# A change to a kernel

A Trainium2 kernel in raw Bass. Each change is traced through the code before it is run; then its result is given, and at the end why.

## The inputs

From the reference program:

~~~python
kernel_name = 'mk_gps_d1_gnn_r32_1caf4e'
~~~

The reference program's inputs, by name, type and shape:

~~~text
x: float32 [3125, 256]
src: int32 [50000]
dst: int32 [50000]
edge_attr_128: float32 [50000, 128]
L0_gnn_W_edge: float32 [128, 256]
L0_gnn_b_edge: float32 [256]
L0_gnn_W1: float32 [256, 256]
L0_gnn_b1: float32 [256]
L0_gnn_W2: float32 [256, 256]
L0_gnn_b2: float32 [256]
L0_gnn_eps: float32 []
L0_gnn_gamma: float32 [256]
L0_gnn_beta: float32 [256]
L0_mix_Wq: float32 [256, 256]
L0_mix_Wkv: float32 [512, 256]
L0_mix_Wproj: float32 [256, 256]
L0_mix_bproj: float32 [256]
L0_ffn_Wr: float32 [256, 8]
L0_ffn_br: float32 [8]
L0_ffn_ln_g: float32 [8, 256]
L0_ffn_ln_b: float32 [8, 256]
L0_ffn_W1: float32 [8, 256, 1024]
L0_ffn_b1: float32 [8, 1024]
L0_ffn_W2: float32 [8, 1024, 256]
L0_ffn_b2: float32 [8, 256]
~~~

## The kernel

This version passes the check below. Parts that the changes do not touch are left out, as marked.

~~~python
import concourse.bass as bass
from concourse import mybir
from contextlib import ExitStack
F32 = mybir.dt.float32
F32R = mybir.dt.float32r
I32 = mybir.dt.int32
ALU = mybir.AluOpType
ACT = mybir.ActivationFunctionType
AX = mybir.AxisListType
PE = mybir.EngineType.PE
DVE = mybir.EngineType.DVE
ACT_ENGINE = mybir.EngineType.Activation
POOL = mybir.EngineType.Pool
P = 128
NODES, DIM = 3125, 256
EDGES, EDGE_DIM = 50000, 128
EXPERTS, HIDDEN = 8, 1024
HEAD_DIM = 32
HALVES = DIM // P
TILE = 125
TILES = NODES // TILE
CHUNK_TILES = 5
CHUNKS = TILES // CHUNK_TILES
GT = 6
GROUP = GT * P
GROUPS = -(-EDGES // GROUP)
# ... lines 27 to 42 left out
W_COLS = HALVES * HIDDEN + HIDDEN // P * DIM
W_PIECE = 512
RAWS = 3
STORE_LAG = 6
# ... lines 47 to 57 stand in the diff
assert TAIL <= P and GROUPS % 2 == 0 and SLOTS <= LIST and YS == TOKS and MAIN % TOKS == 0 and MAIN % 2 == 0 and CHUNKS % 2 == 1 and 2 * (TILES + COL_CHUNKS) + 2 == GROUPS == SPLITS + 2
class Chain:
    def __init__(self, eng, sem, base=0):
        self.eng, self.sem, self.base, self.n = eng, sem, base, 0
# ... lines 62 to 65 left out
def build(nc, a, out):
    with ExitStack() as ctx:
        def sb(name, shape, dt=F32):
            return ctx.enter_context(nc.sbuf_tensor(name, shape, dt))
        def sem(name):
            return ctx.enter_context(nc.semaphore(name))
        node_table = nc.dram_tensor("node_table", [NODES, DIM], F32).ap()
# ... lines 73 to 79 left out
        xs = sb("xs", [P, TILES, DIM])
        work_offset = next_offset()
        work = sb("work", [P, 9216])
        wts_offset = next_offset()
        wts = sb("wts", [P, 10752])
        def view(t, lo, *dims):
            n = 1
            for d in dims:
                n *= d
            v = t[:, lo:lo + n]
            if len(dims) == 2:
                v = v.rearrange("p (a b) -> p a b", b=dims[1])
            if len(dims) == 3:
                v = v.rearrange("p (a b c) -> p a b c", b=dims[1], c=dims[2])
            return v
        ea = view(work, 0, 2, GT, EDGE_DIM)
        xg_work = view(work, 1536, 2, GT, DIM)
# ... lines 97 to 103 stand in the diff
        ob = view(work, 6400, 2, 2 * CHUNK_TILES, P)
        oa = view(work, 0, 2, 2 * CHUNK_TILES, P)
        rt = view(work, 0, 6, TILES, EXPERTS)
        oh = work[:, 5120:5120 + 4 * CHUNK_TILES * LIST].rearrange("p (u s t c) -> p u s t c", u=2, s=2, t=CHUNK_TILES)
        tok = view(work, 0, TOKS, DIM)
        xeT = view(work, 1024, 2, HALVES, P)
        hid = view(work, 1536, 2, HIDDEN)
        ys = view(work, 3584, YS, DIM)
        raw = [wts[:, u * W_PIECE:(u + 1) * W_PIECE] for u in range(RAWS)]
# ... lines 113 to 116 left out
        bias = view(wts, 5376, 2, HIDDEN + DIM)
# ... lines 118 to 130 left out
        rel = early[0:GROUPS, 1536:1536 + GROUP]
        src_i = early[0:GROUPS, 2304:2304 + GROUP].bitcast(I32)
        src_f = early[0:GROUPS, 3072:3072 + GROUP]
# ... lines 134 to 136 left out
        relT = sb("relT", [P, GROUPS, GT])
        srcT = sb("srcT", [P, GROUPS, GT], I32)
        idx_cur = sb("idx_cur", [P, GT], I32)
        base_row = sb("base_row", [1, P], I32)
        miss_i = sb("miss_i", [1, 1], I32)
        gstat = sb("gstat", [GROUPS, 4])
        w_edge = sb("w_edge", [P, DIM])
        eaT = sb("eaT", [P, 2, GT, P])
        w1 = sb("w1", [P, HALVES, DIM])
        w2_offset = next_offset()
        w2 = sb("w2", [P, HALVES, DIM])
# ... lines 148 to 151 left out
        wqT = sb("wqT", [P, HALVES, DIM])
        wkvT = sb("wkvT", [P, HALVES, 2 * DIM])
        wpT = sb("wpT", [P, HALVES, DIM])
# ... lines 155 to 160 left out
        b_edge = sb("b_edge", [P, DIM])
        cvec = sb("cvec", [P, 5, HALVES])
        B1, B2, GAMMA, BETA, BPROJ = range(5)
        eps1 = sb("eps1", [P, 1])
# ... lines 165 to 171 left out
        ident = sb("ident", [P, P])
# ... lines 173 to 175 left out
        st = sb("st", [P, TILES, 6])
        ln = sb("ln", [P, 8, TILES])
# ... lines 178 to 207 left out
        bank = [banks[:, i * 512:(i + 1) * 512] for i in range(8)]
        pair01 = banks[:, 0:2 * 512].rearrange("p (b c) -> p b c", b=2)
        eaT_out = pair01[:, :, 0:3 * P]
# ... lines 211 to 216 stand in the diff
        wc_sum = sem("wc_sum")
        wc_ready = sem("wc_ready")
        xw_done = sem("xw_done")
# ... lines 220 to 224 left out
        miss_known = sem("miss_known")
        small_in = sem("small_in")
        ids_in = sem("ids_in")
        pool_chain = sem("pool_chain")
# ... lines 229 to 240 stand in the diff
        tables_ready = sem("tables_ready")
        wT_ready = sem("wT_ready")
        wT_copied = sem("wT_copied")
# ... lines 244 to 252 left out
        onehot_ready = sem("onehot_ready")
# ... lines 254 to 298 left out
        x1_stored = [sem(f"x1_stored{c}") for c in range(CHUNKS)]
# ... lines 300 to 349 left out
        def node_rows(dram, sbuf, c):
            d = dram[c * CHUNK_TILES * TILE:(c + 1) * CHUNK_TILES * TILE, :].rearrange("(p t) d -> p (t d)", p=TILE)
            sbuf = sbuf.rearrange("p t d -> p (t d)")
            return [(d[0:DMA_ROWS], sbuf[0:DMA_ROWS]), (d[DMA_ROWS:TILE], sbuf[DMA_ROWS:TILE])]
        def load_edges(sp, g, n, u, fresh):
            if not fresh:
                sp.wait_ge(eaT_ps, n - 1)
            rows = a["edge_attr_128"][bass.ds(g * GROUP, GROUP), :].rearrange("(p j) d -> p (j d)", j=GT)
            sp.dma_start(ea[:, u].rearrange("p j d -> p (j d)"), rows).then_inc(ea_in[u], 16)
        def load_tail(sp, n, u):
            sp.wait_ge(eaT_ps, n - 1)
            sp.dma_start(ea[0:TAIL, u, 0], a["edge_attr_128"][(GROUPS - 1) * GROUP:EDGES, :]).then_inc(ea_in[u], 16)
# ... lines 362 to 378 left out
        def embed_tail(pe, n, u):
            pe.wait_ge(eaT_ready, n + 1)
            pe.wait_ge(sums_done, PAIRS * n)
            nc.tensor.matmul(bank[2][:, 0:DIM], eaT[:, u, 0], w_edge[:], start=True, stop=True).then_inc(e_ready, PAIRS)
# ... lines 383 to 404 left out
        def copy_window(act, n):
            act.wait_ge(agg_ready, n + 1)
            act.wait_ge(agg_T, n)
            nc.scalar.copy(agg, bank[5][:, 0:DIM]).then_inc(agg_copied, 1)
        def copy_edges(act, n, u, fresh, alone=0):
# ... lines 410 to 412 left out
            nc.scalar.copy(eaT[:, u].rearrange("p (b k) c -> p b (k c)", b=2), eaT_out).then_inc(eaT_ready, 1)
        def copy_tail(act, n, u):
            act.wait_ge(eaT_ps, n + 1)
            act.wait_ge(e_ready, PAIRS * (n - 1))
            nc.scalar.copy(eaT[:, u, 0], eaT_out[:, 0, 0:P]).then_inc(eaT_ready, 1)
# ... lines 418 to 429 left out
        def mark_from_psum(dve, g, u):
            dve.wait_ge(mx_ctx, g // 2)
            nc.vector.tensor_tensor(onehot[:, u], numbers.unsqueeze(1).to_broadcast([P, GT, P]),
                                    relT[:, g].unsqueeze(2).to_broadcast([P, GT, P]), ALU.is_equal).then_inc(onehot_ready, 1)
# ... lines 434 to 436 left out
        def add_tail(dve, n, r, b, u):
            dve.wait_ge(e_ready, PAIRS * (n + 1))
            dve.wait_ge(xg_in[b][0], 32 * r + 16)
            nc.vector.tensor_tensor(msg[:, u, 0], bank[2][:, 0:DIM], xg[b][:, 0], ALU.add).then_inc(sums_done, PAIRS)
        def add_nodes(dve, n, r, b, u):
            for q in range(PAIRS):
                dve.wait_ge(e_ready, PAIRS * n + q + 1)
                dve.wait_ge(xg_in[b][q], 32 * (r + 1))
                nc.vector.tensor_tensor(msg[:, u, 2 * q:2 * q + 2],
                                        bank[2 + q][:].rearrange("p (k c) -> p k c", k=2),
                                        xg[b][:, 2 * q:2 * q + 2], ALU.add).then_inc(sums_done, 1)
        def add_window(dve, n, start, mixed, fresh=False):
# ... lines 449 to 453 left out
            nc.vector.tensor_tensor(w, bank[5][:, DIM:2 * DIM].rearrange("p (h c) -> p h c", h=HALVES),
                                    w, ALU.add).then_inc(agg_read, 1)
# ... lines 456 to 473 left out
        def store_split(sp, i):
            e, lo = i // W_PIECES, i % W_PIECES * W_PIECE
            sp.wait_ge(raw_low, i + 1)
            sp.dma_start(split_table[e, :, lo:lo + W_PIECE], raw_hi[i % RAWS][:].bitcast(F32)).then_inc(split_stored[i % RAWS], 16)
            sp.dma_start(split_table[e, :, W_COLS + lo:W_COLS + lo + W_PIECE], raw_lo[i % RAWS][:].bitcast(F32)).then_inc(split_stored[i % RAWS], 16)
        def round_high(act, i):
# ... lines 480 to 482 left out
            nc.scalar.copy(raw_hi[i % RAWS][:], raw[i % RAWS]).then_inc(raw_high, 1)
        def round_low(dve, i):
# ... lines 485 to 487 left out
            nc.vector.tensor_tensor(raw_lo[i % RAWS][:], raw[i % RAWS], raw_hi[i % RAWS][:].bitcast(F32), ALU.subtract
# ... lines 489 to 491 left out
        def load_biases(sp, e):
            sp.dma_start(bias[:, e % 2, 0:HIDDEN], a["L0_ffn_b1"][e].partition_broadcast(P)).then_inc(bias_in[e % 2], 16)
            sp.dma_start(bias[:, e % 2, HIDDEN:HIDDEN + DIM], a["L0_ffn_b2"][e].partition_broadcast(P)).then_inc(bias_in[e % 2], 16)
        @block.sync
        def _(sp):
            def load_x(c):
                for d, s in node_rows(a["x"], xs[:, c * CHUNK_TILES:(c + 1) * CHUNK_TILES], c):
                    sp.dma_start(s, d).then_inc(x_in[c], 16)
            load_x(0)
            sp.wait_ge(ids_memset, 2)
            for name, t in (("dst", dst_i), ("src", src_i)):
                v = a[name]
# ... lines 504 to 525 stand in the diff
            for t, name in ((ln_g, "L0_ffn_ln_g"), (ln_b, "L0_ffn_ln_b")):
# ... lines 527 to 536 stand in the diff
                load_edges(sp, n, n, n % 2, False)
                with nc.allow_non_contiguous_dma(reason="small columns of constants"):
                    for s, d in loads[2 * (n - 2):2 * (n - 1)]:
# ... lines 540 to 545 left out
                if 0 <= c < CHUNKS:
                    for d, s in node_rows(a["x"], xs[:, c * CHUNK_TILES:(c + 1) * CHUNK_TILES], c):
# ... lines 548 to 553 left out
            sp.wait_ge(miss_known, 1)
# ... lines 555 to 580 left out
            sp.wait_ge(y_sum, CHUNKS - 1)
# ... lines 582 to 586 left out
            def weights_there(e):
                sp.wait_ge(bias_in[e % 2], 32 * (e // 2 + 1))
                sp.wait_ge(w_in[e % 2], 16 * (e // 2 + 1))
                sp.sem_inc(w_ready, 1)
            sp.wait_ge(tk_stored, 32 * CHUNKS)
# ... lines 592 to 609 left out
        def _(pool):
            step = Chain(pool, pool_chain)
            nc.gpsimd.iota(iota_i[:], pattern=[[1, P]], base=0, channel_multiplier=0).then_inc(consts_made, 1)
            nc.gpsimd.iota(part_i[:], pattern=[[1, 1]], base=0, channel_multiplier=1).then_inc(consts_made, 1)
            nc.gpsimd.iota(tokid_i[:].rearrange("p (c k) -> p c k", c=CHUNKS), pattern=[[CHUNK_TILES * TILE, CHUNKS], [1, CHUNK_TILES]], base=0,
                           channel_multiplier=CHUNK_TILES).then_inc(consts_made, 1)
            step(nc.gpsimd.memset(ident[:], 0.0))
            nc.gpsimd.affine_select(out=ident[:], in_=ident[:], compare_op=ALU.not_equal, fill=1.0, base=0,
                                    pattern=[[-1, P]], channel_multiplier=1).then_inc(consts_made, 1)
            nc.gpsimd.memset(ones[:], 1.0).then_inc(consts_made, 1)
            nc.gpsimd.memset(wc_rows[:], 0.0).then_inc(consts_made, 1)
            pool.wait_ge(consts_made, 6)
            nc.gpsimd.tensor_copy(turn_route[:, 0:P], ident[:]).then_inc(consts_made, 1)
            nc.gpsimd.tensor_copy(turn_route[:, P + HALVES * EXPERTS:], ident[:]).then_inc(consts_made, 1)
            step(nc.gpsimd.memset(below[:], 1.0))
            nc.gpsimd.affine_select(out=below[:], in_=below[:], compare_op=ALU.is_gt, fill=0.0, base=0,
                                    pattern=[[1, P]], channel_multiplier=-1).then_inc(consts_made, 1)
            step(nc.gpsimd.memset(blocks[:], 0.0))
            for b in range(P // HEAD_DIM):
                s = slice(b * HEAD_DIM, (b + 1) * HEAD_DIM)
                step(nc.gpsimd.memset(blocks[s, s], 1.0))
# ... lines 631 to 640 stand in the diff
                    pool.wait_ge(sums_done, PAIRS * (n - NB + 1))
                for j in range(tiles):
                    pool.indirect_dma_start(out=xg[n % NB][0:rows, j], out_offset=None, in_=node_table,
                                            in_offset=bass.IndirectOffsetOnAxis(ap=srcT[0:rows, n, j:j + 1], axis=0)
                                            ).then_inc(xg_in[n % NB][j // 2], 16)
            pool.wait_ge(miss_known, 1)
            again = pool.value_load(miss_i[0:1, 0:1], min_val=0, max_val=1)
            with pool.If(again > 0):
                with pool.Fori(0, WINDOWS) as w:
                    with pool.Fori(0, GROUPS) as g:
# ... lines 651 to 654 left out
                        nc.gpsimd.tensor_copy(idx_cur[:], srcT[:, bass.ds(g, 1)].rearrange("p a j -> p (a j)")
                                              ).then_inc(idx_ready, 1)
                        pool.wait_ge(idx_ready, m + 1)
                        pool.sem_inc(pool_passed, 1)
# ... lines 659 to 664 left out
            for c in range(1, CHUNKS):
                pool.wait_ge(y_relu, 2 * c + 2)
                nc.gpsimd.tensor_tensor(y_cur[c], y_cur[c], qT[:, :, c * CHUNK_TILES * TILE:(c + 1) * CHUNK_TILES * TILE],
                                        ALU.add).then_inc(y_sum, 1)
            pool.wait_ge(tk_stored, 32 * CHUNKS)
# ... lines 670 to 672 left out
            def fetch(j, r, u, fresh):
# ... lines 674 to 678 left out
                pool.sem_inc(pool_passed, 1)
# ... lines 680 to 682 left out
            def put(j, u, b, fresh=False):
# ... lines 684 to 688 left out
                pool.sem_inc(pool_passed, 1)
                pool.indirect_dma_start(out=out, out_offset=bass.IndirectOffsetOnAxis(ap=rowc[:, u:u + 1], axis=0),
                                        in_=ys[:, b], in_offset=None, bounds_check=NODES - 1, oob_is_err=False,
                                        compute_op=ALU.add).then_inc(acc_in, 16)
# ... lines 693 to 713 left out
        def _(pe):
            pe.wait_ge(consts_made, 12)
            def keep_busy(b, n):
# ... lines 717 to 728 stand in the diff
                if c == 0:
                    pe.wait_ge(wc_ready, 2)
                pe.wait_ge(xT_copied, 3 * c + 3)
                lo = c * CHUNK_TILES * TILE
                for j, (a0, n) in enumerate(((0, SPLIT), (SPLIT, CHUNK_TILES - SPLIT))):
                    first = XROWS - EXPERTS - (j * CHUNKS + c) * EXPERTS
                    for h in range(HALVES):
                        last = nc.tensor.matmul(bank[7][0:XROWS, 0:n * TILE], wc_rows[:, h, first:first + XROWS],
# ... lines 737 to 776 stand in the diff
                if t == 0:
                    pe.wait_ge(miss_known, 1)
                else:
                    pe.wait_ge(mx_qT, t)
                for k in range(HALVES):
                    last = nc.tensor.matmul(bank[6][0:TILE, :], qT[:, k, t * TILE:(t + 1) * TILE], wkvT[:, k], start=(k == 0), stop=(k == 1))
                last.then_inc(mx_kv, 1)
            def mix_q(t):
                pe.wait_ge(mx_kv_out, 3 * t + 3)
                pe.wait_ge(mx_k, t + 1)
                for o in range(HALVES):
                    for k in range(HALVES):
                        last = nc.tensor.matmul(bank[6][:, o * P:o * P + TILE], wqT[:, k, o * P:(o + 1) * P],
# ... lines 790 to 830 left out
                        last = nc.tensor.matmul(bank[6 + o][:, 0:COLS], attn_w[:, h, o * P:(o + 1) * P], qn[:, h],
                                                start=(h == 0), stop=(h == 1))
                    last.then_inc(ao_ps, 1)
# ... lines 834 to 840 stand in the diff
                if n + 1 < GROUPS:
                    transpose_group(n + 1)
                if n < GROUPS - 1:
                    embed_edges(pe, n, n % 2, n == 0)
                else:
                    embed_tail(pe, n, n % 2)
# ... lines 847 to 852 stand in the diff
                    aggregate(pe, n - 1, (n - 1) % 2, n == 1)
                if n < 2 * TILES:
                    if n % 2 == 0:
# ... lines 856 to 869 left out
            with pe.If(again > 0):
# ... lines 871 to 873 left out
                nc.tensor.transpose(bank[4][:, GT * GROUPS:(GT + 1) * GROUPS], rel[:, 0:P], ident[0:GROUPS, 0:GROUPS]).then_inc(pass_T, 1)
# ... lines 875 to 994 left out
            def slot_down(j, e, fresh):
# ... lines 996 to 1001 left out
                for k in range(HIDDEN // P):
                    if k % 4 == 0:
                        pe.wait_ge(hidT_low, 2 * j + k // 4 + 1)
                    lo = HALVES * HIDDEN + k * DIM
# ... lines 1006 to 1039 left out
            second = pe.value_load(more_i[0:1, 0:1], min_val=0, max_val=1)
            with pe.If(second > 0):
                slots(MAIN, SLOTS - MAIN)
            with pe.Else():
# ... lines 1044 to 1062 stand in the diff
                act.wait_ge(xT_ps, c + 1)
# ... lines 1064 to 1085 stand in the diff
                if t >= 1:
                    act.wait_ge(mx_k, t)
                    act.wait_ge(mx_ctx, t)
                nc.scalar.activation(ek[0:TILE], bank[6][0:TILE, 0:DIM], ACT.Exp).then_inc(mx_kv_out, 1)
                nc.scalar.activation(bank[6][0:TILE, 0:DIM], bank[6][0:TILE, 0:DIM], ACT.Relu).then_inc(mx_kv_out, 1)
                nc.scalar.copy(v_t[0:TILE, :, 0:P], bank[6][0:TILE, DIM:2 * DIM].rearrange("p (h c) -> p h c", h=HALVES)
# ... lines 1092 to 1102 left out
            def copy_attn_w():
                act.wait_ge(attn_w_ps, 2)
                nc.scalar.copy(attn_w[:], bank[7][:].rearrange("p (h c) -> p h c", h=2)).then_inc(attn_w_copied, 1)
# ... lines 1106 to 1116 left out
                                         bias=cvec[:, BPROJ, o:o + 1]).then_inc(ao_ready, 1)
            def copy_group(n):
                if n < GROUPS - 1:
# ... lines 1120 to 1131 stand in the diff
                    else:
                        mix_q(n // 2 - 1)
                if n == DEN0:
# ... lines 1135 to 1150 left out
                if n == 4:
                    act.wait_ge(weights_in, WEIGHT_DMAS * 16)
                    nc.scalar.copy(w1_hi[:], w1[:]).then_inc(w12_high, 1)
                if n == 6:
                    nc.scalar.copy(w2_hi[:], w2[:]).then_inc(w12_high, 1)
# ... lines 1156 to 1166 left out
            def high_h(c, u):
# ... lines 1168 to 1171 left out
                nc.scalar.copy(h_hi[:, u], hT[:, :, c * COLS:(c + 1) * COLS]).then_inc(h_high, 1)
# ... lines 1173 to 1195 left out
            nc.scalar.activation(bns[:, 1], bns[:, 0], ACT.Sqrt).then_inc(bn_sd, 1)
# ... lines 1197 to 1202 left out
            nc.scalar.activation(ln[0:TILE, 6:8], ln[0:TILE, 2:4], ACT.Sqrt).then_inc(l2_sd, 1)
# ... lines 1204 to 1228 left out
            act.wait_ge(tk_ready, CHUNKS)
# ... lines 1230 to 1242 left out
            def slot_high(j, u, fresh):
# ... lines 1244 to 1246 left out
                nc.scalar.copy(xeT_hi[:, u], xeT[:, u]).then_inc(xe_hi, 1)
# ... lines 1248 to 1279 left out
        def _(dve):
            step = Chain(dve, dve_chain)
            def moments_to_ln(chain, t, n):
                s = st[0:TILE, bass.ds(t, n)].rearrange("p t s -> p s t")
                L = ln[0:TILE, :, bass.ds(t, n)]
                chain(nc.vector.tensor_tensor(L[:, 0], s[:, 1], s[:, 4], ALU.subtract))
                chain(nc.vector.tensor_tensor(L[:, 1], s[:, 1], s[:, 4], ALU.add))
                chain(nc.vector.tensor_tensor(L[:, 0], L[:, 0], L[:, 0], ALU.mult))
                chain(nc.vector.tensor_tensor(L[:, 2], s[:, 2], s[:, 5], ALU.add))
                chain(nc.vector.scalar_tensor_tensor(out=L[:, 2], in0=L[:, 2], scalar=4.0 / DIM, in1=L[:, 0],
                                                     op0=ALU.mult, op1=ALU.add))
# ... lines 1291 to 1349 stand in the diff
            step(nc.vector.scalar_tensor_tensor(out=span, in0=dst_f, scalar=float(FAR), in1=rel,
                                                op0=ALU.is_lt, op1=ALU.mult))
            nc.vector.tensor_reduce(gstat[:, 1:2], span, AX.X, ALU.max).then_inc(top_ready, 1)
            dve.wait_ge(top_T, 1)
            step(nc.vector.tensor_reduce(gstat[0:1, 3:4], bank[6][0:1, 0:GROUPS], AX.X, ALU.max))
            nc.vector.tensor_scalar(miss_i[:], gstat[0:1, 3:4], float(WINDOW), None, ALU.is_ge).then_inc(miss_known, 1)
            dve.wait_ge(miss_known, 1)
            def mix_h(t):
# ... lines 1358 to 1360 left out
                nc.vector.scalar_tensor_tensor(out=w, in0=qT[:, :, t * TILE:(t + 1) * TILE], scalar=eps1[:], in1=w,
                                               op0=ALU.mult, op1=ALU.add).then_inc(mx_h, 1)
            def h_group(n):
                if n % 2 == 0 and n < 2 * TILES:
                    if n // 2 % CHUNK_TILES == 0:
                        dve.wait_ge(xT_copied, 3 * (n // 2 // CHUNK_TILES + 1))
                    mix_h(n // 2)
            def mix_k(t):
# ... lines 1369 to 1371 left out
                nc.vector.scalar_tensor_tensor(out=k_t[0:TILE], in0=ek[0:TILE], scalar=1.0, in1=bank[6][0:TILE, 0:DIM],
                                               op0=ALU.min, op1=ALU.add).then_inc(mx_k, 1)
            def mix_q(t):
                dve.wait_ge(mx_q_out, 2 * t + 2)
                nc.vector.scalar_tensor_tensor(out=qT[:, :, t * TILE:(t + 1) * TILE], in0=eq[:], scalar=1.0, in1=by_half(bank[6]),
                                               op0=ALU.min, op1=ALU.add).then_inc(mx_qT, 1)
            def mask_context():
                dve.wait_ge(mx_ctx, TILES)
                for h in range(HALVES):
                    c = bank[7][:, h * (P + 2):h * (P + 2) + P + 1]
                    nc.vector.tensor_tensor(ctx_m[:, h], c[:, 0:P], blocks[:], ALU.mult).then_inc(ctx_masked, 1)
# ... lines 1383 to 1389 left out
            def attn_norm(c):
# ... lines 1391 to 1393 left out
                nc.vector.scalar_tensor_tensor(out=qn, in0=dinv[:, c % 2], scalar=1e6,
                                               in1=qT[:, :, c * COLS:(c + 1) * COLS],
                                               op0=ALU.min, op1=ALU.mult).then_inc(qn_ready, 1)
            def windows_from(g):
                return nc.values_load_multi_w_load_instructions(base_row[0:1, g:g + GT], engines=(DVE,), min_val=0,
# ... lines 1399 to 1401 left out
            for n in range(GROUPS):
                if n + 1 < GROUPS:
                    h_group(n + 1)
                last = n == GROUPS - 1
                if n >= 2:
                    add_window(dve, n - 2, starts[(n - 2) % GT], mixed_by(n + 1), n == 2)
                if n >= 2:
                    dve.wait_ge(agg_ready, n - 1)
                if last:
                    mark_tail(dve, n % 2)
                elif n < 2 or n > 2 * TILES:
                    mark_window(dve, n, n % 2)
                else:
                    if n == 2:
# ... lines 1416 to 1435 left out
                if n == 5:
                    dve.wait_ge(w12_high, 1)
                    nc.vector.tensor_tensor(w1_lo[:], w1[:], w1_hi[:].bitcast(F32), ALU.subtract).then_inc(w12_low, 1)
                if n == 7:
                    dve.wait_ge(w12_high, 2)
                    nc.vector.tensor_tensor(w2_lo[:], w2[:], w2_hi[:].bitcast(F32), ALU.subtract).then_inc(w12_low, 1)
# ... lines 1442 to 1449 left out
            with dve.If(again > 0):
                nc.vector.tensor_scalar(rel, rel, float(WINDOW), None, ALU.is_ge).then_inc(pass_tables, 1)
                dve.wait_ge(pass_tables, 1)
                nc.vector.scalar_tensor_tensor(out=rel, in0=dst_f, scalar=float(4 * FAR), in1=rel,
                                               op0=ALU.add, op1=ALU.mult).then_inc(pass_tables, 1)
                dve.wait_ge(pass_tables, 2)
                nc.vector.tensor_scalar(rel, rel, float(4 * FAR), None, ALU.subtract).then_inc(pass_tables, 1)
# ... lines 1457 to 1461 left out
                nc.vector.memset(relT[:, GROUPS - 1], -4.0 * FAR).then_inc(pass_tables, 1)
# ... lines 1463 to 1465 left out
                with dve.Fori(0, WINDOWS) as w:
                    dve.wait_ge(pass_done, w + 1)
                    dve.sem_inc(pass_begun, 1)
# ... lines 1469 to 1473 left out
                    nc.vector.tensor_scalar(relT[:], relT[:], float(WINDOW), None, ALU.subtract).then_inc(pass_done, 1)
# ... lines 1475 to 1514 left out
            nc.vector.tensor_scalar(bns[:, 0], mv[:, :, 1], LN_EPS, None, ALU.add).then_inc(bn_step, 1)
# ... lines 1516 to 1519 left out
            nc.vector.tensor_tensor(bns[:, 3], cvec[:, BETA], bns[:, 0], ALU.subtract).then_inc(bn_step, 1)
            dve.wait_ge(x_again, 32 * CHUNKS)
# ... lines 1522 to 1536 left out
            nc.vector.tensor_tensor(y_cur[0], y_cur[0], qT[:, :, 0:CHUNK_TILES * TILE], ALU.add).then_inc(y_first, 1)
            for c in range(CHUNKS):
                for b, m in enumerate((2, 2, 1)):
# ... lines 1540 to 1544 left out
                    nc.vector.tensor_tensor(rows, turned, rows, ALU.add).then_inc(x1_ready, 1)
# ... lines 1546 to 1552 left out
            dve.wait_ge(x1_stats, CHUNKS)
            L = [ln[0:TILE, k] for k in range(8)]
# ... lines 1555 to 1558 left out
            nc.vector.tensor_scalar(L[3], L[3], LN_EPS, None, ALU.add).then_inc(l2_step, 1)
# ... lines 1560 to 1562 left out
            dve.wait_ge(lg_added, 3 * CHUNKS)
# ... lines 1564 to 1566 left out
            nc.vector.scalar_tensor_tensor(out=L[5], in0=L[1], scalar=-0.5, in1=L[4],
                                           op0=ALU.mult, op1=ALU.mult).then_inc(l2_step, 1)
# ... lines 1569 to 1572 left out
            for s, src in ((0, lg), (1, R[:, 3])):
# ... lines 1574 to 1577 left out
                if s == 1:
                    nc.vector.tensor_tensor(S[:, 2], S[:, 1], S[:, 0], ALU.subtract).then_inc(gate_in, 1)
# ... lines 1580 to 1583 left out
            nc.vector.tensor_tensor(R[:, 2], R[:, 0], R[:, 1], ALU.add).then_inc(cnt_ready, 1)
# ... lines 1585 to 1605 left out
            nc.vector.tensor_tensor(S[:, 5], S[:, 3], S[:, 4], ALU.mult).then_inc(gate_ready, 1)
# ... lines 1607 to 1643 left out
            dve.wait_ge(list_step, CHUNKS)
# ... lines 1645 to 1659 left out
            def slot_bias(j, u, e, fresh):
                for c in range(2):
# ... lines 1662 to 1665 left out
                    nc.vector.tensor_tensor(hid[:, u, c * 512:(c + 1) * 512], bank[1 + c][:], b1, ALU.add).then_inc(hid_b, 1)
            def slot_copy(j, fresh):
                for c in range(2):
# ... lines 1669 to 1671 left out
                    nc.vector.tensor_tensor(hidT_lo[:, 4 * c:4 * c + 4], bank[3 + c][:].rearrange("p (k c) -> p k c", k=4),
                                            hidT_hi[:, 4 * c:4 * c + 4].bitcast(F32), ALU.subtract).then_inc(hidT_low, 1)
# ... lines 1674 to 1731 left out
~~~

## The check

Each version is built for the chip and then run in the instruction-level simulator with its race detector on. The run must end, and the outputs must be finite and agree with the reference within bounds. A version can fail by a data race, a semaphore race, a deadlock, NaN or inf, wrong values, a read of memory that it has not written, or a refusal by the build. The simulator fills memory that was never written with NaN and refuses most reads of bytes that still belong to an earlier tile. The race detector takes semaphore waits and drains, with what follows from them, as order. Queue order serves between TensorE's matmuls and transposes, except in the row-tile case below; on another engine it does not order a compute instruction's write after an earlier compute instruction's read, whatever the distance. It also counts as data races, when nothing orders them, two engines on one PSUM bank and 32-partition quadrant, reads included; two matmuls from different row tiles of one tiling mode into one bank and quadrant; and two Pool instructions in which different Q7 cores both read or both write the same 16 partitions, the cores being counted from each operand's start partition. A wait on an engine's compute instruction covers its earlier compute instructions. Most reads of SBUF or PSUM bytes last written under another tensor's name are refused, padding included.

## Change 1, to the kernel above

~~~diff
--- before.py
+++ after.py
@@ -47,11 +47,11 @@
 W_PIECES = W_COLS // W_PIECE
 SPLITS = EXPERTS * W_PIECES
 CONST_DMAS = 10
-WEIGHT_DMAS = 7
+WEIGHT_DMAS = 5
 SPLIT = 3
 XROWS = 2 * CHUNKS * EXPERTS
-STAGES = 4
-LEAD = ((0,), (1, 2), (3, 4))
+ROUNDS = ((0, 1), (1, 2), (2, 3), (3, 5))
+BY_POOL = 3
 FAR = 8192
 LN_EPS = 1e-5
 DMA_ROWS = 112
@@ -97,7 +97,7 @@
         xg = [xg_work[:, 0], xg_work[:, 1]]
         msg = view(work, 4608, 2, GT, DIM)
         onehot = view(work, 7680, 2, GT, P)
-        table_stage = view(work, 1536, STAGES * CHUNK_TILES, DIM).rearrange("p (u t) d -> p u t d", u=STAGES)
+        table_stage = [view(t, o, CHUNK_TILES, DIM) for t, o in ((work, 1536), (work, 2816), (work, 4096), (work, 5376), (wts, 0))]
         w_natural = view(work, 7168, 8, DIM)
         z1 = view(work, 0, 2, HALVES, COLS)
         y_cur = [view(work, o, HALVES, CHUNK_TILES * TILE) for o in (0, 1250, 5120, 6370, 7620)]
@@ -211,6 +211,7 @@
         numbers = bank[7][:, 3 * P:4 * P]
         x_in = [sem(f"x_in{c}") for c in range(CHUNKS)]
         consts_in = sem("consts_in")
+        w_edge_in = sem("w_edge_in")
         weights_in = sem("weights_in")
         xT_ps = sem("xT_ps")
         xT_copied = sem("xT_copied")
@@ -229,12 +230,15 @@
         pool_passed = sem("pool_passed")
         consts_made = sem("consts_made")
         dve_chain = sem("dve_chain")
+        stats_ready = sem("stats_ready")
         var_ready = sem("var_ready")
         sd_ready = sem("sd_ready")
         ln_ready = sem("ln_ready")
         xn_ready = sem("xn_ready")
-        rows_ready = sem("rows_ready")
-        rows_stored = [sem(f"rows_stored{i}") for i in range(STAGES)]
+        xn_last = sem("xn_last")
+        rows_pool = sem("rows_pool")
+        rows_dve = sem("rows_dve")
+        rows_stored = sem("rows_stored")
         ids_memset = sem("ids_memset")
         rel_ready = sem("rel_ready")
         ids_T = sem("ids_T")
@@ -504,22 +508,9 @@
                 full = (GROUPS - 1) * GROUP
                 sp.dma_start(t[0:GROUPS - 1], v[0:full].rearrange("(g e) -> g e", e=GROUP)).then_inc(ids_in, 16)
                 sp.dma_start(t[GROUPS - 1:GROUPS, 0:TAIL], v[full:EDGES].unsqueeze(0)).then_inc(ids_in, 16)
-            load_x(2)
+            load_x(3)
             load_x(4)
-            weights = [
-                (w_natural[:, 0:2], a["L0_mix_Wq"].rearrange("(r p) c -> p r c", p=P)),
-                (w_natural[:, 2:6], a["L0_mix_Wkv"].rearrange("(r p) c -> p r c", p=P)),
-                (w_natural[:, 6:8], a["L0_mix_Wproj"].rearrange("(r p) c -> p r c", p=P)),
-                (w_edge[:], a["L0_gnn_W_edge"]),
-                (w1[:], a["L0_gnn_W1"].rearrange("(k p) c -> p k c", p=P)),
-                (w2[:], a["L0_gnn_W2"].rearrange("(k p) c -> p k c", p=P)),
-                (eps1[:], a["L0_gnn_eps"].partition_broadcast(P)),
-            ]
-            assert len(weights) == WEIGHT_DMAS
-            for s, d in weights:
-                sp.dma_start(s, d).then_inc(weights_in, 16)
             load_edges(sp, 0, 0, 0, True)
-            load_edges(sp, 1, 1, 1, True)
             loads = [(br[:], a["L0_ffn_br"].partition_broadcast(P))]
             for n, name in enumerate(("L0_gnn_b1", "L0_gnn_b2", "L0_gnn_gamma", "L0_gnn_beta", "L0_mix_bproj")):
                 loads.append((cvec[:, n], a[name].rearrange("(h p) -> p h", p=P)))
@@ -527,10 +518,18 @@
                 for h in range(HALVES):
                     loads.append((t[:, :, h], a[name][:, h * P:(h + 1) * P].rearrange("e p -> p e")))
             assert len(loads) == CONST_DMAS
-            for c in range(CHUNKS):
-                sp.wait_ge(rows_ready, c + 1)
-                for d, s in node_rows(node_table, table_stage[:, c % STAGES], c):
-                    sp.dma_start(d, s).then_inc(rows_stored[c % STAGES], 16)
+            for c, ready, n in ((0, rows_pool, 1), (1, rows_pool, 2), (4, rows_dve, 1), (2, rows_pool, 3), (3, rows_dve, 2)):
+                sp.wait_ge(ready, n)
+                for d, s in node_rows(node_table, table_stage[c], c):
+                    sp.dma_start(d, s).then_inc(rows_stored, 16)
+            sp.dma_start(w_edge[:], a["L0_gnn_W_edge"]).then_inc(w_edge_in, 16)
+            sp.dma_start(w_natural[:, 2:6], a["L0_mix_Wkv"].rearrange("(r p) c -> p r c", p=P)).then_inc(weights_in, 16)
+            load_edges(sp, 1, 1, 1, True)
+            sp.dma_start(w_natural[:, 0:2], a["L0_mix_Wq"].rearrange("(r p) c -> p r c", p=P)).then_inc(weights_in, 16)
+            sp.dma_start(w_natural[:, 6:8], a["L0_mix_Wproj"].rearrange("(r p) c -> p r c", p=P)).then_inc(weights_in, 16)
+            sp.dma_start(w1[:], a["L0_gnn_W1"].rearrange("(k p) c -> p k c", p=P)).then_inc(weights_in, 16)
+            sp.dma_start(w2[:], a["L0_gnn_W2"].rearrange("(k p) c -> p k c", p=P)).then_inc(weights_in, 16)
+            sp.wait_ge(rows_stored, 32 * CHUNKS)
             for i in range(RAWS):
                 load_raw(sp, i)
             for n in range(2, GROUPS - 1):
@@ -631,10 +630,35 @@
             nc.gpsimd.memset(tiny[:], 1e-30).then_inc(consts_made, 1)
             nc.gpsimd.memset(qT[:, :, NODES:NODES_PAD], 0.0).then_inc(consts_made, 1)
             nc.gpsimd.memset(v_t[:], 1.0).then_inc(consts_made, 1)
+            def moments(r):
+                lo, hi = ROUNDS[r]
+                pool.wait_ge(stats_ready, r + 1)
+                v = st[0:TILE, lo * CHUNK_TILES:hi * CHUNK_TILES].rearrange("p t s -> p s t")
+                L = ln[0:TILE, :, lo * CHUNK_TILES:hi * CHUNK_TILES]
+                step(nc.gpsimd.tensor_tensor(L[:, 0], v[:, 1], v[:, 4], ALU.subtract))
+                step(nc.gpsimd.tensor_tensor(L[:, 1], v[:, 1], v[:, 4], ALU.add))
+                step(nc.gpsimd.tensor_tensor(L[:, 0], L[:, 0], L[:, 0], ALU.mult))
+                step(nc.gpsimd.tensor_tensor(L[:, 2], v[:, 2], v[:, 5], ALU.add))
+                step(nc.gpsimd.tensor_scalar(L[:, 2], L[:, 2], 1.0 / DIM, LN_EPS, ALU.mult, ALU.add))
+                step(nc.gpsimd.tensor_scalar(L[:, 0], L[:, 0], 0.25, None, ALU.mult))
+                step(nc.gpsimd.tensor_tensor(L[:, 2], L[:, 2], L[:, 0], ALU.add))
+                pool.sem_inc(var_ready, 1)
+            def add_bias(c):
+                if c == 0:
+                    pool.wait_ge(small_in, 48)
+                pool.wait_ge(xn_ready, CHUNK_TILES * (c + 1))
+                nc.gpsimd.tensor_tensor(table_stage[c][0:TILE], xs[0:TILE, c * CHUNK_TILES:(c + 1) * CHUNK_TILES],
+                                        b_edge[0:TILE].unsqueeze(1).to_broadcast([TILE, CHUNK_TILES, DIM]), ALU.add
+                                        ).then_inc(rows_pool, 1)
+            for r in range(3):
+                moments(r)
+            add_bias(0)
+            moments(3)
+            for c in range(1, BY_POOL):
+                add_bias(c)
             nc.gpsimd.memset(hT[:], 0.0).then_inc(h_zero, 1)
-            for u in range(STAGES):
-                pool.wait_ge(rows_stored[u], 32 * len(range(u, CHUNKS, STAGES)))
-            pool.wait_ge(tables_ready, 5)
+            pool.wait_ge(rows_stored, 32 * CHUNKS)
+            pool.wait_ge(tables_ready, 2)
             for n in range(GROUPS):
                 rows, tiles = (P, GT) if n < GROUPS - 1 else (TAIL, 1)
                 if n >= NB:
@@ -717,12 +741,19 @@
                 for i in range(n):
                     nc.tensor.matmul(bank[b][:, 0:P], ones[:], ones[:], start=True, stop=True)
             def x_transpose(c):
-                pe.wait_ge(xn_ready, CHUNK_TILES * (c + 1))
-                pe.wait_ge(xT_copied, 3 * c)
+                if c < CHUNKS - 1:
+                    pe.wait_ge(xn_ready, CHUNK_TILES * (c + 1))
+                else:
+                    pe.wait_ge(xn_last, CHUNK_TILES)
+                if c == 1:
+                    pe.wait_ge(wc_ready, 1)
+                    pe.wait_ge(tables_ready, 2)
+                if c >= 2:
+                    pe.wait_ge(xT_copied, 3 * (c - 1))
                 for k in range(CHUNK_TILES):
                     for h in range(HALVES):
                         o = ((k % 2) * HALVES + h) * TILE
-                        last = nc.tensor.transpose(bank[k // 2][:, o:o + TILE],
+                        last = nc.tensor.transpose(bank[3 * (c % 2) + k // 2][:, o:o + TILE],
                                                    xs[0:TILE, c * CHUNK_TILES + k, h * P:(h + 1) * P], ident[0:TILE, 0:TILE])
                 last.then_inc(xT_ps, 1)
             def x_route(c):
@@ -737,40 +768,46 @@
                                                 qT[:, h, lo + a0 * TILE:lo + (a0 + n) * TILE], start=(c == 0 and j == 0 and h == 0),
                                                 stop=(c == CHUNKS - 1), skip_group_check=True)
                 last.then_inc(xw_done, 1)
-            pe.wait_ge(small_in, 32)
+            pe.wait_ge(small_in, 48)
             for k in range(HALVES):
                 last = nc.tensor.matmul(bank[3][:, 0:EXPERTS], ones[:], wr[:, k], start=(k == 0), stop=(k == 1))
             last.then_inc(wc_sum, 1)
             keep_busy(0, 16)
             pe.wait_ge(rel_ready, 1)
-            nc.tensor.transpose(bank[6][0:1, 0:GROUPS], gstat[:, 0:1], ident[0:GROUPS, 0:GROUPS])
-            for j in range(GT):
-                nc.tensor.transpose(bank[4][:, j * GROUPS:(j + 1) * GROUPS], rel[:, j:GROUP:GT], ident[0:GROUPS, 0:GROUPS])
-            nc.tensor.transpose(bank[4][:, GT * GROUPS:(GT + 1) * GROUPS], rel[:, 0:P], ident[0:GROUPS, 0:GROUPS])
             for j in range(GT):
                 nc.tensor.transpose(bank[5][:, j * GROUPS:(j + 1) * GROUPS], src_f[:, j:GROUP:GT], ident[0:GROUPS, 0:GROUPS])
             nc.tensor.transpose(bank[5][:, GT * GROUPS:(GT + 1) * GROUPS], src_f[:, 0:P], ident[0:GROUPS, 0:GROUPS]).then_inc(ids_T, 1)
             x_transpose(0)
+            x_transpose(1)
             x_route(0)
-            x_transpose(1)
             x_transpose(2)
             x_route(1)
-            pe.wait_ge(weights_in, WEIGHT_DMAS * 16)
-            pe.wait_ge(tables_ready, 5)
-            for rb in range(8):
-                for k in range(HALVES):
-                    if rb < 2:
-                        o = bank[3][:, k * 256 + rb * P:k * 256 + (rb + 1) * P]
-                    elif rb < 6:
-                        o = bank[4 + k][:, (rb - 2) * P:(rb - 1) * P]
-                    else:
-                        o = bank[6][:, k * 256 + (rb - 6) * P:k * 256 + (rb - 5) * P]
-                    last = nc.tensor.transpose(o, w_natural[:, rb, k * P:(k + 1) * P], ident[:])
-            last.then_inc(wT_ready, 1)
             x_transpose(3)
             x_route(2)
             x_transpose(4)
             x_route(3)
+            pe.wait_ge(xT_copied, 3 * (CHUNKS - 1))
+            pe.wait_ge(rel_ready, 2)
+            nc.tensor.transpose(bank[5][0:1, 0:GROUPS], gstat[:, 0:1], ident[0:GROUPS, 0:GROUPS])
+            for j in range(GT):
+                nc.tensor.transpose(bank[6][:, j * GROUPS:(j + 1) * GROUPS], rel[:, j:GROUP:GT], ident[0:GROUPS, 0:GROUPS])
+            nc.tensor.transpose(bank[6][:, GT * GROUPS:(GT + 1) * GROUPS], rel[:, 0:P], ident[0:GROUPS, 0:GROUPS]).then_inc(ids_T, 1)
+            def turn_weights():
+                pe.wait_ge(weights_in, WEIGHT_DMAS * 16)
+                pe.wait_ge(miss_known, 1)
+                for rb in range(2, 6):
+                    for k in range(HALVES):
+                        last = nc.tensor.transpose(bank[5 + k][:, (rb - 2) * P:(rb - 1) * P], w_natural[:, rb, k * P:(k + 1) * P],
+                                                   ident[:])
+                last.then_inc(wT_ready, 1)
+                pe.wait_ge(wT_copied, 2)
+                for rb in range(2):
+                    for i in range(2):
+                        for k in range(HALVES):
+                            last = nc.tensor.transpose(bank[5 + i][:, k * 256 + rb * P:k * 256 + (rb + 1) * P],
+                                                       w_natural[:, 6 * i + rb, k * P:(k + 1) * P], ident[:])
+                last.then_inc(wT_ready, 1)
+                pe.wait_ge(wT_copied, 4)
             def transpose_group(n):
                 transpose_edges(pe, n, n // 2, n % 2, n == 0, GT if n < GROUPS - 1 else 1).then_inc(eaT_ps, 1)
             def mix_kv(t):
@@ -834,7 +871,7 @@
             pe.wait_ge(xT_copied, 3 * CHUNKS)
             transpose_group(0)
             x_route(4)
-            pe.wait_ge(wT_copied, 4)
+            pe.wait_ge(w_edge_in, 16)
             for n in range(GROUPS):
                 if n >= 2:
                     turn_window(pe, n - 2)
@@ -847,6 +884,7 @@
                 if n == 0:
                     pe.wait_ge(top_ready, 1)
                     nc.tensor.transpose(bank[6][0:1, 0:GROUPS], gstat[:, 1:2], ident[0:GROUPS, 0:GROUPS]).then_inc(top_T, 1)
+                    turn_weights()
                 if n == DEN0:
                     attn_weights()
                 if n >= 1:
@@ -1044,19 +1082,21 @@
                 pe.nop()
         @block.scalar
         def _(act):
+            for c in (1, 2):
+                for d, s in node_rows(a["x"], xs[:, c * CHUNK_TILES:(c + 1) * CHUNK_TILES], c):
+                    act.dma_start(s, d).then_inc(x_in[c], 16)
             act.dma_start(b_edge[:], a["L0_gnn_b_edge"].partition_broadcast(P)).then_inc(small_in, 16)
             with nc.allow_non_contiguous_dma(reason="small columns of constants"):
                 act.dma_start(wr[:], a["L0_ffn_Wr"].rearrange("(k p) e -> p k e", p=P)).then_inc(small_in, 16)
-            for c in (1, 3):
-                for d, s in node_rows(a["x"], xs[:, c * CHUNK_TILES:(c + 1) * CHUNK_TILES], c):
-                    act.dma_start(s, d).then_inc(x_in[c], 16)
-            act.wait_ge(consts_made, 12)
-            def normalise_x(r, chunks):
-                lo, hi = chunks[0] * CHUNK_TILES, (chunks[-1] + 1) * CHUNK_TILES
+            act.dma_start(eps1[:], a["L0_gnn_eps"].partition_broadcast(P)).then_inc(small_in, 16)
+            nc.scalar.preload_act_table(ACT.Sqrt)
+            def normalise_x(r):
+                lo, hi = ROUNDS[r]
+                tiles = slice(lo * CHUNK_TILES, hi * CHUNK_TILES)
                 act.wait_ge(var_ready, r + 1)
-                nc.scalar.activation(ln[0:TILE, 3, lo:hi], ln[0:TILE, 2, lo:hi], ACT.Sqrt).then_inc(sd_ready, 1)
+                nc.scalar.activation(ln[0:TILE, 3, tiles], ln[0:TILE, 2, tiles], ACT.Sqrt).then_inc(sd_ready, 1)
                 act.wait_ge(ln_ready, r + 1)
-                for t in range(lo, hi):
+                for t in range(lo * CHUNK_TILES, (lo + 1) * CHUNK_TILES):
                     nc.scalar.activation(xs[0:TILE, t], xs[0:TILE, t], ACT.Identity, bias=ln[0:TILE, 5, t:t + 1],
                                          scale=ln[0:TILE, 4, t:t + 1]).then_inc(xn_ready, 1)
             def copy_xT(c):
@@ -1064,22 +1104,15 @@
                 for b, m in enumerate((2, 2, 1)):
                     t = c * CHUNK_TILES + 2 * b
                     nc.scalar.copy(qT[:, :, t * TILE:(t + m) * TILE].rearrange("p h (m c) -> p h m c", m=m),
-                                   bank[b][:, 0:m * HALVES * TILE].rearrange("p (m h c) -> p h m c", m=m, h=HALVES)
+                                   bank[3 * (c % 2) + b][:, 0:m * HALVES * TILE].rearrange("p (m h c) -> p h m c", m=m, h=HALVES)
                                    ).then_inc(xT_copied, 1)
-            normalise_x(0, LEAD[0])
+            for r in range(3):
+                normalise_x(r)
             copy_xT(0)
-            normalise_x(1, LEAD[1])
-            copy_xT(1)
-            normalise_x(2, LEAD[2])
-            copy_xT(2)
-            act.wait_ge(wT_ready, 1)
-            nc.scalar.copy(wqT[:], bank[3][:].rearrange("p (k c) -> p k c", k=2)).then_inc(wT_copied, 1)
-            for k in range(2):
-                nc.scalar.copy(wkvT[:, k], bank[4 + k][:]).then_inc(wT_copied, 1)
-            nc.scalar.copy(wpT[:], bank[6][:].rearrange("p (k c) -> p k c", k=2)).then_inc(wT_copied, 1)
-            for c in range(3, CHUNKS):
+            normalise_x(3)
+            for c in range(1, CHUNKS):
                 copy_xT(c)
-            act.wait_ge(xn_ready, TILES)
+            act.wait_ge(xn_ready, TILES - CHUNK_TILES)
             nc.scalar.preload_act_table(ACT.Exp)
             def mix_kv(t):
                 act.wait_ge(mx_kv, t + 1)
@@ -1120,12 +1153,21 @@
                     copy_edges(act, n, n % 2, n < 2)
                 else:
                     copy_tail(act, n, n % 2)
+            def copy_weights():
+                act.wait_ge(wT_ready, 1)
+                for k in range(2):
+                    nc.scalar.copy(wkvT[:, k], bank[5 + k][:]).then_inc(wT_copied, 1)
+                act.wait_ge(wT_ready, 2)
+                for t, b in ((wqT, 5), (wpT, 6)):
+                    nc.scalar.copy(t[:], bank[b][:].rearrange("p (k c) -> p k c", k=2)).then_inc(wT_copied, 1)
             copy_group(0)
             act.wait_ge(xw_done, CHUNKS)
             nc.scalar.copy(xw[:], bank[7][0:XROWS, 0:SPLIT * TILE]).then_inc(xw_copied, 1)
             for n in range(GROUPS):
                 if n + 1 < GROUPS:
                     copy_group(n + 1)
+                if n == 0:
+                    copy_weights()
                 if 1 <= n <= 2 * TILES:
                     if n % 2 == 1:
                         mix_kv(n // 2)
@@ -1291,59 +1333,69 @@
                 chain(nc.vector.tensor_scalar(L[:, 2], L[:, 2], 0.25, LN_EPS, ALU.mult, ALU.add))
             nc.vector.memset(dst_i, FAR).then_inc(ids_memset, 1)
             nc.vector.memset(src_i, 0).then_inc(ids_memset, 1)
-            def norm_of_x(r, chunks):
-                lo, n = chunks[0] * CHUNK_TILES, len(chunks) * CHUNK_TILES
-                for c in chunks:
-                    dve.wait_ge(x_in[c], 32)
-                    for t in range(c * CHUNK_TILES, (c + 1) * CHUNK_TILES):
-                        last = nc.vector.bn_stats(st[0:TILE, t], xs[0:TILE, t])
-                step(last)
-                moments_to_ln(step, lo, n)
-                dve.sem_inc(var_ready, 1)
+            def stats_of(c):
+                dve.wait_ge(x_in[c], 32)
+                for t in range(c * CHUNK_TILES, (c + 1) * CHUNK_TILES):
+                    last = nc.vector.bn_stats(st[0:TILE, t], xs[0:TILE, t])
+                return last
+            def scale_of(r):
+                lo, n = ROUNDS[r][0] * CHUNK_TILES, (ROUNDS[r][1] - ROUNDS[r][0]) * CHUNK_TILES
                 dve.wait_ge(sd_ready, r + 1)
                 step(nc.vector.reciprocal(ln[0:TILE, 4, lo:lo + n], ln[0:TILE, 3, lo:lo + n]))
                 nc.vector.scalar_tensor_tensor(out=ln[0:TILE, 5, lo:lo + n], in0=ln[0:TILE, 1, lo:lo + n], scalar=-0.5,
                                                in1=ln[0:TILE, 4, lo:lo + n], op0=ALU.mult, op1=ALU.mult).then_inc(ln_ready, 1)
+            def normalise_x(c):
+                dve.wait_ge(ln_ready, len(ROUNDS))
+                for t in range(c * CHUNK_TILES, (c + 1) * CHUNK_TILES):
+                    nc.vector.tensor_scalar(xs[0:TILE, t], xs[0:TILE, t], ln[0:TILE, 4, t:t + 1], ln[0:TILE, 5, t:t + 1],
+                                            ALU.mult, ALU.add).then_inc(xn_last, 1)
             def add_bias(c):
-                dve.wait_ge(xn_ready, CHUNK_TILES * (c + 1))
-                if c >= STAGES:
-                    dve.wait_ge(rows_stored[c % STAGES], 32)
-                nc.vector.tensor_tensor(table_stage[0:TILE, c % STAGES], xs[0:TILE, c * CHUNK_TILES:(c + 1) * CHUNK_TILES],
+                if c < CHUNKS - 1:
+                    dve.wait_ge(xn_ready, CHUNK_TILES * (c + 1))
+                else:
+                    dve.wait_ge(xn_last, CHUNK_TILES)
+                nc.vector.tensor_tensor(table_stage[c][0:TILE], xs[0:TILE, c * CHUNK_TILES:(c + 1) * CHUNK_TILES],
                                         b_edge[0:TILE].unsqueeze(1).to_broadcast([TILE, CHUNK_TILES, DIM]), ALU.add
-                                        ).then_inc(rows_ready, 1)
-            norm_of_x(0, LEAD[0])
+                                        ).then_inc(rows_dve, 1)
+            stats_of(0).then_inc(stats_ready, 1)
+            scale_of(0)
+            stats_of(1).then_inc(stats_ready, 1)
+            stats_of(2).then_inc(stats_ready, 1)
+            dve.wait_ge(ids_in, 64)
+            nc.vector.tensor_copy(src_f, src_i).then_inc(rel_ready, 1)
+            scale_of(1)
+            stats_of(3)
+            scale_of(2)
+            stats_of(4).then_inc(stats_ready, 1)
+            tail = slice((GT + 1) * GROUPS - 1, (GT + 1) * GROUPS)
+            dve.wait_ge(ids_T, 1)
+            nc.vector.tensor_copy(srcT[:], bank[5][:, 0:GT * GROUPS].rearrange("p (j g) -> p g j", j=GT)
+                                  ).then_inc(tables_ready, 1)
+            dve.wait_ge(tables_ready, 1)
+            nc.vector.tensor_copy(srcT[:, GROUPS - 1, 0:1], bank[5][:, tail]).then_inc(tables_ready, 1)
+            scale_of(3)
+            normalise_x(4)
+            dve.wait_ge(small_in, 48)
+            add_bias(4)
+            add_bias(3)
             dve.wait_ge(wc_sum, 1)
             dve.wait_ge(consts_made, 12)
             nc.vector.scalar_tensor_tensor(out=wc, in0=bank[3][:, 0:EXPERTS].unsqueeze(1).to_broadcast([P, HALVES, EXPERTS]),
                                            scalar=-1.0 / DIM, in1=wr[:], op0=ALU.mult, op1=ALU.add).then_inc(wc_ready, 1)
             dve.wait_ge(wc_ready, 1)
             nc.vector.tensor_copy(wc_rows[:, :, XROWS - EXPERTS:XROWS], wc).then_inc(wc_ready, 1)
-            dve.wait_ge(ids_in, 64)
             step(nc.vector.tensor_copy(dst_f, dst_i))
             step(nc.vector.tensor_reduce(gstat[:, 0:1], dst_f, AX.X, ALU.min))
             step(nc.vector.tensor_scalar(gstat[:, 0:1], gstat[:, 0:1], 0.0, float(NODES - 1), ALU.max, ALU.min))
             step(nc.vector.tensor_scalar(rel, dst_f, gstat[:, 0:1], None, ALU.subtract))
-            step(nc.vector.tensor_copy(src_f, src_i))
             nc.vector.memset(gstat[:, 2:3], 0.0).then_inc(rel_ready, 1)
-            norm_of_x(1, LEAD[1])
-            dve.wait_ge(small_in, 32)
-            add_bias(0)
             step(nc.vector.tensor_copy(iota_f[:], iota_i[:]))
-            dve.wait_ge(ids_T, 1)
-            tail = slice((GT + 1) * GROUPS - 1, (GT + 1) * GROUPS)
-            nc.vector.tensor_copy(srcT[:], bank[5][:, 0:GT * GROUPS].rearrange("p (j g) -> p g j", j=GT)
+            dve.wait_ge(ids_T, 2)
+            nc.vector.tensor_copy(relT[:], bank[6][:, 0:GT * GROUPS].rearrange("p (j g) -> p g j", j=GT)
                                   ).then_inc(tables_ready, 1)
-            nc.vector.tensor_copy(relT[:], bank[4][:, 0:GT * GROUPS].rearrange("p (j g) -> p g j", j=GT)
-                                  ).then_inc(tables_ready, 1)
-            nc.vector.tensor_copy(base_row[:, 0:GROUPS], bank[6][0:1, 0:GROUPS]).then_inc(tables_ready, 1)
-            dve.wait_ge(tables_ready, 3)
-            nc.vector.tensor_copy(srcT[:, GROUPS - 1, 0:1], bank[5][:, tail]).then_inc(tables_ready, 1)
-            nc.vector.tensor_copy(relT[:, GROUPS - 1, 0:1], bank[4][:, tail]).then_inc(tables_ready, 1)
-            norm_of_x(2, LEAD[2])
-            for c in range(1, CHUNKS - 1):
-                add_bias(c)
-            add_bias(CHUNKS - 1)
-            dve.wait_ge(weights_in, WEIGHT_DMAS * 16)
+            nc.vector.tensor_copy(base_row[:, 0:GROUPS], bank[5][0:1, 0:GROUPS]).then_inc(tables_ready, 1)
+            dve.wait_ge(tables_ready, 4)
+            nc.vector.tensor_copy(relT[:, GROUPS - 1, 0:1], bank[6][:, tail]).then_inc(tables_ready, 1)
             step(nc.vector.tensor_scalar(eps1[:], eps1[:], 1.0, None, ALU.add))
             step(nc.vector.tensor_copy(part_f[:], part_i[:]))
             step(nc.vector.tensor_copy(tokid[:], tokid_i[:]))
~~~

### Trace

1. The diff, hunk by hunk.
 - Constants: `WEIGHT_DMAS` 5, `ROUNDS`, `BY_POOL`.
 - `table_stage`: five views, at work 1536, 2816, 4096, 5376 and wts 0.
 - Semaphores: `w_edge_in`, `stats_ready`, `xn_last`, `rows_pool`, `rows_dve`, one `rows_stored`.
 - SP: x chunks 3 and 4; weight DMAs after the node rows; `load_edges(1)` among them.
 - Pool: `moments`, `add_bias` for chunks 0 to 2, gathers wait for `rows_stored` and `tables_ready` 2.
 - PE: `x_transpose` alternates banks 0-2 and 3-5; ids in two parts; `turn_weights` moves inside group 0 of the main loop, banks 5 and 6.
 - ACT: x chunks 1 and 2, eps1 load, Sqrt preload, `copy_weights` after `copy_group(1)`.
 - DVE: split stats and scale, chunk 4 normalised, `weights_in` wait removed, tables moved.

2. Statistics rounds. `stats_ready` reaches 1 after chunk 0, 2 after chunk 1, 3 after chunk 2. Chunk 3 has no increment, and chunk 4 gives 4. ROUNDS cover chunk 0, chunk 1, chunk 2, then 3 and 4. `moments(3)` waits for 4, and a wait on an engine's compute instruction covers its earlier compute instructions, so chunk 3 is covered. Variance: (s2+s5)/256 + eps + 0.25·(difference)², the same value as the old (4/256·sum + difference²)·0.25 + eps. Values hold.

3. Could the rounds deadlock? Pool runs moments 0, 1, 2, then `add_bias(0)` needs `xn_ready` 5, given by ACT in round 0. ACT round 2 needs `ln_ready` 3, from DVE `scale_of(2)` after `stats_of(3)`. ACT `copy_xT(0)` needs PE `x_transpose(0)`, which needs `small_in` 48, `rel_ready` 1 and `xn_ready` 5. None of these needs ACT round 3. DVE `ids_T` 1 comes before `x_transpose(0)` on PE. `scale_of(3)` needs `sd_ready` 4, from ACT after `copy_xT(0)`. PE `x_transpose(1)` needs `wc_ready` 1, reached after `add_bias(3)`, that is `xn_ready` 20, and ACT gives that before waiting for `xT_ps` 2. No cycle in the printed lines.

4. Node rows. SP stores chunks in the order 0, 1, 4, 2, 3. `rows_pool` 1, 2, 3 are chunks 0, 1, 2; `rows_dve` 1, 2 are chunks 4, 3. These match. The sole waits on `rows_stored` are for 160 = 10 DMAs × 16, the full total. The wts view covers 0 to 1280, and raw pieces (wts 0 to 1536) load after 160. Gathers write work 1536 to 4608, after 160 also.

5. PSUM in the prologue. `x_transpose(1)` uses banks 3, 4, 5; the bank 3 reader `wc` is closed by `wc_ready` 1, and the bank 5 srcT readers by `tables_ready` 2. `x_transpose(2)` waits for `xT_copied` 3, (3) for 6, (4) for 9. The gstat transpose into bank 5 waits for 12, so chunk 3's copies are done. Bank 6 is new for relT. DVE reads it after `ids_T` 2, and `top_T`'s write follows `top_ready`, later on DVE. Banks hold.

6. eps1 and small loads. DVE waits for `small_in` 48 = 3×16 before `add_bias(4)`, so the eps1 update is ordered after its DMA. `w_edge` has its own wait for 16 on PE before the loop. `tables_ready` counts: srcT 1, its tail 2, relT and base_row 4, relT tail 5. Pool needs srcT only, closed by 2.

7. `turn_weights` banks. Both passes write banks 5 and 6. `miss_known` closes DVE's read of bank 6; `wT_copied` 2 closes the ACT reads between passes; 4 closes them before later use. ACT reaches `copy_weights` after `copy_group(1)`, whose transposes PE issues before `embed_edges(0)`. PE is able to supply it, so no hang appears.

8. Which bytes does `turn_weights` read? `w_natural = view(work, 7168, 8, DIM)`: Wq blocks 0-1 at 7168 to 7680, Wkv blocks 2-5 at 7680 to 8704, Wproj blocks 6-7 at 8704 to 9216. `onehot = view(work, 7680, 2, GT, P)` puts u=0 at 7680 to 8448 and u=1 at 8448 to 9216. `msg` u=1 is 6144 to 7680. So onehot lies exactly over Wkv and Wproj, and msg tiles 4 and 5 of u=1 over Wq.

9. Is msg u=1 closed? `add_nodes` for n=1 waits for `e_ready` of group 1, whose matmul PE issues in n=1, after both weight turns. A completion wait there covers the earlier PE reads. Closed.

10. Is onehot u=0 closed? Before the change, PE ran all weight transposes before the loop, then `top_T` in group 0. DVE's `dve.wait_ge(top_T, 1)` therefore covered the weight reads, and DVE also waited for `weights_in`. After the change PE issues the `top_T` transpose first and then `turn_weights()`, which itself does `pe.wait_ge(miss_known, 1)`. DVE signals `miss_known` 1, waits for its own value, for `h_zero` 1 and for `xT_copied` 3, and enters its loop. At n=0, `h_group(1)` does nothing and `mark_window(dve, 0, 0)` marks onehot u=0, 7680 to 8448. PE is meanwhile released to read Wkv blocks 2, 3 and 4 from those same floats.

11. Does another printed wait order the two? `agg_ready` waits begin at n=2. `top_T` precedes the turn. No printed DVE line waits for `wT_ready` or `wT_copied`, and the diff adds none. The body of `mark_window` is left out, as are some lines before the loop; the diff leaves them unchanged, and `top_T` supplied the order until now. `mark_window(1)` has the same exposure on 8448 to 9216 (Wkv block 5 and Wproj), since of PE `add_nodes` for n=0 needs only embeddings issued before the turn.

12. The DMA side has the same gap. SP writes `w_natural[:, 2:6]` and `[:, 6:8]` late, after the node rows. The removed `dve.wait_ge(weights_in, ...)` was DVE's direct order after them, and PE's remaining `weights_in` wait sits after `top_T`. DVE's onehot write at u=1 is thus unordered with the Wproj landing as well. The Trainium skill's overview states that engines run in parallel and only semaphores order them.

13. Weighing: the prologue counts, banks and rounds close. The onehot write against the PE transposes of `w_natural` has no ordering in the printed lines. Wrong projections could follow, but the race detector would report first. The remaining doubt is a hidden wait in `mark_window`. The forecast is a data race in SBUF at work 7680 onward.

Verdict before the run: it fails with a data race (chance of passing: 12 in 100).

### Result

The version failed with a data race.

~~~text
RaceCondition: Single-core race (core 0)
WRITE(work) without proper synchronization with prior op READ(work) which is PE instruction #123, but this WRITE is only synchronized with PE instructions through #122.
Prior Instruction I-2710 :  PE Matmult wait:S[miss_known]>=1 out=[dt.float32@banks_set+2560:[[4096, 128], [1, 128]]] in=[dt.float32@ident_set:[[128, 128], [1, 128]], dt.float32@work_set+7680:[[9216, 128], [1, 128]]] start_tensor_calc=True stop_tensor_calc=True is_transpose=True tile_size=(128, 128) tile_position=(0, 0) 
Current Instruction I-9824 : DVE TensorTensor out=[dt.float32@work_set+7680:[[9216, 128], [1, 768]]] in=[dt.float32@iota_f_set:[[128, 128], [0, 6], [1, 128]], dt.float32@relT_set:[[396, 128], [1, 6], [0, 128]]] op=AluOpType.is_equal  update:S[onehot_ready]++1
  F
~~~

## Trying a fix

Step 10 found it, with step 11's second half: PE #123 is the Wkv read at work 7680 into bank 5 (2560), I-9824 writes 768 floats of `onehot` there, and `top_T` covers PE only through #122. `wT_ready` 2 before DVE's loop covers both halves and step 12's DMAs.

~~~diff
--- before.py
+++ after.py
@@ -1452,4 +1452,5 @@
             dve.wait_ge(h_zero, 1)
             h_group(0)
+            dve.wait_ge(wT_ready, 2)
             for n in range(GROUPS):
                 if n + 1 < GROUPS:
~~~

The second `wT_ready` increment sits on the last weight transpose, so it covers all reads of `w_natural` and, through PE's own wait, the loads. The new risk is a cycle: PE and ACT reach both turns needing from DVE only `miss_known`, `top_ready` and prologue signals, all given before its loop. A left-out wait, or a second fault hidden behind the first, remains possible, but the printed order favours a pass. Chance of passing: 84 in 100.

The patched version passed the check.

The run confirms that this wait closes the reported race and that no deadlock or hidden fault follows in the simulator; it was not run on a chip. The patch cures the fault. Group 0's marks overlap blocks 2 to 4 alone, all read in the first turn, so by the printed lines `wT_ready` 1 there and 2 at group 1 should do, which was not run; the overlap of group 0's marking with the second turn is given up. No run isolated the DMA half.

## Why change 1 failed

The deciding rule is the checker's: a write needs a semaphore path from an earlier read on another engine. Before the change, `top_T` supplied it, because the weight transposes preceded it on PE; DVE's own `weights_in` wait ordered the marks after the loads. The Trainium skill's overview calls unsynchronised access to one memory a real hazard. A chip could turn 0/1 marks into projection weights, or let a late Wproj load overwrite the marks at u=1.

The trace in hindsight. The trace's forecast was right. Steps 8 and 10 decided it, and both hold. Steps 11 and 13 left a doubt over the left-out body of `mark_window`; the message settles it for group 0. Step 12's exposure, the late `w_natural` DMA against the one-hot write, is closed in the patched version, because `wT_ready` 2 follows PE's `weights_in` wait. That exposure alone, and step 11's at u=1, were not run by themselves.

To carry over. When a change moves reads of a staged buffer to after the instruction whose semaphore another engine waits on, list every view over those bytes and check that each later write there is ordered, directly or through other waits, after the moved reads, and after the loads that a removed wait used to cover.
